# A change to a kernel

A Trainium2 kernel in raw Bass. Each change is traced through the code before it is run; then its result is given, and at the end why.

## The inputs

The reference program's inputs, by name, type and shape:

~~~text
L0_attn_x: float32 [1, 2048, 128]
L0_attn_W_disp: float32 [128, 256]
L0_attn_W_val: float32 [128, 128]
L0_attn_rel_pos_emb: float32 [64, 16]
L0_attn_W_strain: float32 [16, 16]
L0_attn_W_pos: float32 [16, 16]
L0_attn_W_bond: float32 [16, 1]
L0_attn_W_dmg: float32 [16, 16]
L0_attn_b_dmg: float32 [16]
L0_attn_W_dmg_out: float32 [16, 1]
L0_attn_b_dmg_out: float32 [1]
L0_attn_W_cproj: float32 [128, 128]
L0_ffn_m1: float32 [128, 64]
L0_ffn_m2: float32 [64, 8, 64]
L0_ffn_mb: float32 [8, 64]
L0_ffn_w1: float32 [128, 8, 64]
L0_ffn_w2: float32 [64, 8, 128]
L0_ffn_b2: float32 [128]
L1_attn_in_proj_w: float32 [512, 128]
L1_attn_out_proj_w: float32 [128, 256]
L1_attn_conv_w_f: float32 [256, 4]
L1_attn_conv_b_f: float32 [256]
L1_attn_x_proj_w_f: float32 [40, 256]
L1_attn_dt_proj_w_f: float32 [256, 8]
L1_attn_dt_proj_b_f: float32 [256]
L1_attn_A_log_f: float32 [256, 16]
L1_attn_D_f: float32 [256]
L1_attn_conv_w_r: float32 [256, 4]
L1_attn_conv_b_r: float32 [256]
L1_attn_x_proj_w_r: float32 [40, 256]
L1_attn_dt_proj_w_r: float32 [256, 8]
L1_attn_dt_proj_b_r: float32 [256]
L1_attn_A_log_r: float32 [256, 16]
L1_attn_D_r: float32 [256]
L1_ffn_Wg: float32 [128, 128]
L1_ffn_bg: float32 [128]
L1_ffn_We: float32 [8, 128, 128]
L1_ffn_be: float32 [8, 128]
L2_attn_in_proj_w: float32 [384, 128]
L2_attn_in_proj_b: float32 [384]
L2_attn_out_proj_w: float32 [128, 128]
L2_attn_out_proj_b: float32 [128]
L2_attn_Qp_w: float32 [64, 128]
L2_attn_Qp_b: float32 [64]
L2_attn_Kp_w: float32 [64, 128]
L2_attn_Kp_b: float32 [64]
L2_attn_Vp_w: float32 [128, 128]
L2_attn_Vp_b: float32 [128]
L2_attn_lam: float32 []
L2_attn_ff1_w: float32 [512, 128]
L2_attn_ff1_b: float32 [512]
L2_attn_ff2_w: float32 [128, 512]
L2_attn_ff2_b: float32 [128]
L2_attn_ln1_g: float32 [128]
L2_attn_ln1_b: float32 [128]
L2_attn_ln2_g: float32 [128]
L2_attn_ln2_b: float32 [128]
L2_ffn_w1_w: float32 [512, 128]
L2_ffn_w1_s: float32 [512]
L2_ffn_w2_w: float32 [512, 128]
L2_ffn_w2_s: float32 [512]
L2_ffn_h1_w: float32 [512, 512]
L2_ffn_h1_s: float32 [512]
L2_ffn_h2_w: float32 [512, 512]
L2_ffn_h2_s: float32 [512]
L2_ffn_w3_w: float32 [128, 512]
L2_ffn_w3_s: float32 [128]
L3_attn_w_qkv: float32 [384, 128]
L3_attn_w_o: float32 [128, 128]
L3_ffn_w_gate: int32 [384, 128]
L3_ffn_w_up: int32 [384, 128]
L3_ffn_w_down: int32 [128, 384]
~~~

## The kernel

This version passes the check below. Parts that the changes do not touch are left out, as marked.

~~~python
from contextlib import ExitStack
import concourse.bass as bass
from concourse import mybir
P = 128
T = 2048
TB = T // P
C = 128
CH = 512
NCH = T // CH
F32 = mybir.dt.float32
BF16 = mybir.dt.bfloat16
I32 = mybir.dt.int32
# ... lines 13 to 32 left out
    def sb(self, name, shape, dt=F32):
        return self.ctx.enter_context(self.nc.sbuf_tensor(f"{self.tag}_{name}", shape, dt))
# ... lines 35 to 62 left out
def layernorm_transpose(nc, g, tag, load=None, src=None, affine=None, natural=None, transposed=True):
    src = g.X if src is None else src
    with ExitStack() as ctx:
# ... lines 66 to 74 left out
        norm_ready, tr_ready, ht_ready = r.sem("norm_ready"), r.sem("tr_ready"), r.sem("ht_ready")
        scale_ready, norm_act = r.sem("scale_ready"), r.sem("norm_act_ready")
        nm = r.sb("minus_mean", [P, TB])
        loads = r.sem("weights_loaded")
        with nc.Block() as block:
            @block.sync
            def _(sp):
                if load is not None:
                    n = load(sp, loads)
                    sp.wait_ge(loads, 16 * n)
            @block.vector
            def _(dve):
                step = Steps(dve, steps)
                for b in range(TB):
                    last = dve.bn_stats(st[:, b, :], src[:, b, :])
                step(last)
                for b in range(TB):
                    last = dve.bn_aggr(mv[:, b, :], st[:, b, :])
                step(last)
                step(dve.tensor_scalar(ve[:, :], mv[:, :, 1], 1.0e-5, None, ALU.add))
                dve.nop().then_inc(var_ready, 1)
                dve.wait_ge(std_ready, 1)
                step(dve.reciprocal(rs[:, :], sd[:, :]))
                step(dve.tensor_tensor(tmp[:, :], rs[:, :], rs[:, :], ALU.mult))
                step(dve.tensor_tensor(tmp[:, :], tmp[:, :], ve[:, :], ALU.mult))
                step(dve.tensor_scalar(tmp[:, :], tmp[:, :], -0.5, 1.5, ALU.mult, ALU.add))
                step(dve.tensor_tensor(rs[:, :], rs[:, :], tmp[:, :], ALU.mult))
                dve.scalar_tensor_tensor(nm[:, :], mv[:, :, 0], -1.0, rs[:, :], ALU.mult, ALU.mult).then_inc(scale_ready, 1)
                plain = affine is None
                for b in range(0, TB, 2):
                    ins = dve.tensor_scalar(xn[:, b, :], src[:, b, :], mv[:, b, 0:1], rs[:, b:b + 1], ALU.subtract, ALU.mult)
                    if plain:
                        ins.then_inc(norm_ready, 1)
                if not plain:
                    step(ins)
                    dve.wait_ge(norm_act, TB // 2)
                    step(dve.tensor_tensor(xn[:, :, :], xn[:, :, :], affine[0].unsqueeze(1).broadcast_to([P, TB, C]), ALU.mult))
                    dve.tensor_tensor(xn[:, :, :], xn[:, :, :], affine[1].unsqueeze(1).broadcast_to([P, TB, C]), ALU.add).then_inc(norm_ready, TB // 2)
                for q in range(1, NCH if transposed else 1, 2):
                    dve.wait_ge(tr_ready, q + 1)
                    dve.tensor_copy(g.hT[:, q * CH:(q + 1) * CH], g.ps[:, q * CH:(q + 1) * CH]).then_inc(ht_ready, 1)
            @block.scalar
            def _(act):
                act.wait_ge(var_ready, 1)
                act.activation(sd[:, :], ve[:, :], ACT.Sqrt).then_inc(std_ready, 1)
                act.wait_ge(scale_ready, 1)
                for b in range(1, TB, 2):
                    act.activation(xn[:, b, :], src[:, b, :], ACT.Identity, bias=nm[:, b:b + 1], scale=rs[:, b:b + 1]).then_inc(norm_act, 1)
                for q in range(0, NCH if transposed else 0, 2):
                    act.wait_ge(tr_ready, q + 1)
                    act.copy(g.hT[:, q * CH:(q + 1) * CH], g.ps[:, q * CH:(q + 1) * CH]).then_inc(ht_ready, 1)
            @block.tensor
            def _(pe):
                for b in range(TB if transposed else 0):
                    pe.wait_ge(norm_ready if b % 2 == 0 or affine is not None else norm_act, b // 2 + 1 if affine is None else TB // 2)
                    last = pe.transpose(g.ps[:, b * P:(b + 1) * P], xn[:, b, :], g.ident[:, :])
                    if b % 4 == 3:
                        last.then_inc(tr_ready, 1)
def bond_attention(nc, g, I):
    NH, HS, BD, W = 16, 8, 16, 64
    HH = P // BD
    PAD = W
    UB = 2 * W
    NPH = 2 * NCH
    GPP = W // 16
    TPG = 8
    TPP = GPP * TPG
    NT = NPH * TPP
    ND, NP_, NBT = 4, 4, 4
    ON_DVE = ((4, 5, 6, 7), (3, 4, 5, 6, 7))
    RING = (4, 5, 6)
    VB = 7
    with ExitStack() as ctx:
        r = Room(nc, ctx, "l0a")
        A = r.sb("A", [P, 2, 2, PAD + T])
        atb = r.sb("a_of_t", [P, 2, CH])
        wbs = r.sb("reducers", [P, 2, 4, 32])
        wc4 = r.sb("wcomb", [C, 2, 2, P])
        wv = r.sb("wv", [C, C])
        wc = r.sb("wc", [C, C])
# ... lines 155 to 160 stand in the diff
        band = nc.dram_tensor("l0a_band", [2, 4, P, UB * HH], F32, kind="Internal").ap()
        band_zeroed = r.sem("band_zeroed")
        with ExitStack() as ctx2:
            r2 = Room(nc, ctx2, "l0w")
            wd = r2.sb("wd", [C, 2 * P])
            wdT = r2.sb("wdT", [P, 2, C])
            wrep = r2.sb("wrep", [P, 2, BD])
            wblk = r2.sb("wblk", [P, 2, P])
            wpos = r2.sb("wpos", [BD, BD])
            wposr = r2.sb("wposr", [BD, HH, BD])
            relT = r2.sb("relT", [BD, W])
            wo = r2.sb("wo", [P, 2])
            bm = r2.sb("bm", [P, HH])
            bdo = r2.sb("bdo", [P, 1])
            def load(sp, s):
                n = 0
                def ld(dst, src):
                    nonlocal n
                    n += 1
                    sp.dma_start(dst, src, allow_slow_non_contiguous=True).then_inc(s, 16)
                ld(wd[:, :], I["L0_attn_W_disp"])
                ld(wv[:, :], I["L0_attn_W_val"])
                ld(wc[:, :], I["L0_attn_W_cproj"])
                ld(wpos[:, :], I["L0_attn_W_pos"])
                ld(relT[:, :], I["L0_attn_rel_pos_embT"])
                def each_head(dst, src):
                    ld(dst, src.unsqueeze(0).broadcast_to([HH, *src.shape]))
                each_head(wrep[:, 0, :], I["L0_attn_W_dmg"])
                each_head(wrep[:, 1, :], I["L0_attn_W_strain"])
                each_head(wo[:, 0:1], I["L0_attn_W_dmg_out"])
                each_head(wo[:, 1:2], I["L0_attn_W_bond"])
                each_head(bd[:, :], I["L0_attn_b_dmg"].rearrange("(a b) -> a b", b=1))
                ld(bdo[:, :], I["L0_attn_b_dmg_out"].rearrange("(a b) -> a b", b=1).broadcast_to([P, 1]))
                return n
            sel, zr = r2.sem("mask_steps"), r2.sem("zeroed")
            with nc.Block() as block:
                @block.vector
                def _(dve):
                    dve.memset(zero[:, :], 0.0).then_inc(zr, 1)
                    dve.memset(wbs[:, :, :, :], 0.0)
                    dve.memset(A[:, :, :, 0:PAD], 0.0)
                    dve.memset(V[:, :, :, HS:HS + 1], 1.0)
                    dve.memset(VS[:, :, :, HS:HS + 1], 1.0)
                    dve.memset(VS[0:W, 0, :, 0:HS], 0.0)
                @block.gpsimd
                def _(pool):
                    pool.memset(bm[:, :], 1.0).then_inc(sel, 1)
                    pool.wait_ge(sel, 1)
                    pool.affine_select(out=bm[:, :], in_=bm[:, :], compare_op=ALU.is_ge, fill=0.0, base=0,
                                       pattern=[[-BD, HH]], channel_multiplier=1).then_inc(sel, 1)
                    pool.wait_ge(sel, 2)
                    pool.affine_select(out=bm[:, :], in_=bm[:, :], compare_op=ALU.is_ge, fill=0.0, base=BD - 1,
                                       pattern=[[BD, HH]], channel_multiplier=-1)
                @block.sync
                def _(sp):
                    sp.wait_ge(zr, 1)
                    for par in range(2):
                        for b in range(4):
                            sp.dma_start(band[par, b], zero[:, :]).then_inc(band_zeroed, 16)
            layernorm_transpose(nc, g, "ln0", load)
            built, tr_ps, tr_sb = r2.sem("blocks_built"), r2.sem("wd_transposed"), r2.sem("wdT_copied")
            comb, comb_sb, pos_ps = r2.sem("weights_combined"), r2.sem("weights_copied"), r2.sem("pos_in_psum")
            with nc.Block() as block:
                @block.tensor
                def _(pe):
                    for hf in range(2):
                        mm = pe.transpose(g.ps[:, hf * P:(hf + 1) * P], wd[:, hf * P:(hf + 1) * P], g.ident[:, :])
                    mm.then_inc(tr_ps, 1)
                    pe.wait_ge(built, 1)
                    pe.matmul(g.ps[:, 2 * CH:2 * CH + W], wposr[:, :, :].rearrange("k h c -> k (h c)"), relT[:, :],
                              start=True, stop=True).then_inc(pos_ps, 1)
                    pe.wait_ge(tr_sb, 1)
                    for hf in range(2):
                        for k in range(2):
                            n = 2 * hf + k
                            mm = pe.matmul(g.ps[:, CH + n * P:CH + (n + 1) * P], wdT[:, hf, :], wblk[:, k, :], start=True, stop=True)
                    mm.then_inc(comb, 1)
                @block.vector
                def _(dve):
                    for k in range(2):
                        dve.tensor_tensor(wblk[:, k, :].rearrange("p (h c) -> p h c", c=BD),
                                          wrep[:, k, :].unsqueeze(1).broadcast_to([P, HH, BD]),
                                          bm[:, :].unsqueeze(2).broadcast_to([P, HH, BD]), ALU.mult)
                    dve.tensor_copy(wposr[:, :, :], wpos[:, :].unsqueeze(1).broadcast_to([BD, HH, BD])).then_inc(built, 1)
                    dve.wait_ge(tr_ps, 1)
                    dve.tensor_copy(wdT[:, :, :].rearrange("p h c -> p (h c)"), g.ps[:, 0:2 * P]).then_inc(tr_sb, 1)
                    for k in range(2):
# ... lines 248 to 253 stand in the diff
                    dve.tensor_copy(wc4[:, :, :, :].rearrange("c a b m -> c (a b m)"), g.ps[:, CH:2 * CH])
        dd = r.sb("diff_dve", [P, ND, 4, CH])
        dp = r.sb("diff_pool", [P, NP_, 4, CH])
        th = r.sb("tanh", [P, 2, CH])
        L = r.sb("logits", [P, 2 * GPP, CH])
        E = r.sb("exps", [P, 4, W, HH])
        mx = r.sb("maxima", [P, 4, HH])
        bn = r.sb("band_rows", [P, 4, UB, HH])
        bt = r.sb("band_transposed", [P, NBT, 4, P])
        O = r.sb("o", [P, 4, C])
        OT = r.sb("oT", [C, CH])
        rs = r.sb("inverse_sums", [P, 4, HH])
        diff_dve, diff_pool = r.sem("diff_dve"), r.sem("diff_pool")
        gelu_done, reduced = r.sem("gelu_done"), r.sem("reduced")
        tanh_done, logit_done = r.sem("tanh_done"), r.sem("logit_done")
        at_ready, atb_ready = r.sem("a_of_t_in_psum"), r.sem("a_of_t_in_sbuf")
        filled, emptied = r.sem("ring_filled"), r.sem("ring_emptied")
        maxd, expd = r.sem("max_done"), r.sem("exp_done")
        raw, masked = r.sem("first_block_copied"), r.sem("first_block_masked")
        written, loaded = r.sem("band_written"), [r.sem("band_loaded%d" % b) for b in range(4)]
        v_ps, inv, o_done = r.sem("values_in_psum"), r.sem("sums_inverted"), r.sem("o_done")
        ot_ps, ot_sb, y_ps, x_done = r.sem("oT_in_psum"), r.sem("oT_copied"), r.sem("y_in_psum"), r.sem("x_added")
        AQ, LB, BU = 4, 4, 8
        uses = {}
        def use(*key):
            return uses.setdefault(key, len(uses))
        def bank(n):
            return g.ps[:, n * CH:(n + 1) * CH]
        on_dve = [s for s in range(NT) if s % TPG in ON_DVE[s // TPG % 2]]
        on_pool = [s for s in range(NT) if s % TPG not in ON_DVE[s // TPG % 2]]
        turn_dve = {s: i for i, s in enumerate(on_dve)}
        turn_pool = {s: i for i, s in enumerate(on_pool)}
        assert GPP % 2 == 0
        def slot(s):
            if s in turn_dve:
                return dd[:, turn_dve[s] % ND, :, :], diff_dve, turn_dve[s]
            return dp[:, turn_pool[s] % NP_, :, :], diff_pool, turn_pool[s]
        def place(s):
            p, rest = divmod(s, TPP)
            dg, rest = divmod(rest, TPG)
            k, n = divmod(rest, 4)
            return p, p // 2, p % 2, dg, k, n
        def window(s):
            p, q, hf, dg, k, n = place(s)
            first = A[:, hf, k, q * CH + 16 * dg + n + 1:q * CH + 16 * dg + n + 2]
            return bass.AP(first.tensor, first.offset, [list(first.ap[0]), [4, 4], [1, CH]])
        with nc.Block() as block:
            @block.tensor
            def _(pe):
                def claim(*key):
                    u = use(*key)
                    if u >= len(RING):
                        pe.wait_ge(emptied, u - len(RING) + 1)
                    return bank(RING[u % len(RING)])
                def a_rows(q, hf, k):
                    out = claim("a", q, hf, k)
                    pe.matmul(out, wc4[:, hf, k, :], g.hT[:, q * CH:(q + 1) * CH], start=True, stop=True).then_inc(filled, 1)
                def values_rows(q, shifted):
                    out = claim("v", q, shifted)
                    for b in range(4):
                        t0 = (4 * q + b) * P - (W if shifted else 0)
                        o = out[:, b * P:(b + 1) * P]
                        if t0 < 0:
                            mm = pe.matmul(o[W:P, :], g.hT[:, 0:W], wv[:, :], start=True, stop=True)
                        else:
                            mm = pe.matmul(o, g.hT[:, t0:t0 + P], wv[:, :], start=True, stop=True)
                    mm.then_inc(filled, 1)
                def logits_transpose(p, b):
                    out = claim("l", p, b)
                    pe.wait_ge(logit_done, GPP * (p + 1))
                    for dg in range(GPP):
                        mm = pe.transpose(out[:, dg * P:(dg + 1) * P], L[:, p % 2 * GPP + dg, b * P:(b + 1) * P], g.ident[:, :])
                    mm.then_inc(filled, 1)
                def band_transpose(p, i):
                    b, hq = divmod(i, 2)
                    out = claim("b", p, i)
                    pe.wait_ge(loaded[b], 16 * (p + 1))
                    for h in range(4):
                        mm = pe.transpose(out[:, h * P:(h + 1) * P], bn[:, b, :, 4 * hq + h], g.ident[:, :])
                    mm.then_inc(filled, 1)
                def values(p, i):
                    q, hf = divmod(p, 2)
                    b, hq = divmod(i, 2)
                    pe.wait_ge(emptied, use("b", p, i) + 1)
                    if i == 0 and p > 0:
                        pe.wait_ge(o_done, p)
                        if hf == 0:
                            pe.wait_ge(x_done, q)
                    for h in range(4):
                        col = (b * HH + 4 * hq + h) * (HS + 1)
                        for s in range(2):
                            v = VS if s == 0 else V
                            mm = pe.matmul(g.ps[s * W:(s + 1) * W, VB * CH + col:VB * CH + col + HS + 1],
                                           bt[:, i % NBT, h, s * W:(s + 1) * W], v[:, 4 * q + b, hf * HH + 4 * hq + h, :],
                                           start=True, stop=True)
                    mm.then_inc(v_ps, 1)
                def o_transpose(q):
                    pe.wait_ge(o_done, 2 * q + 2)
                    for b in range(4):
                        mm = pe.transpose(g.ps[:, VB * CH + b * P:VB * CH + (b + 1) * P], O[:, b, :], g.ident[:, :])
                    mm.then_inc(ot_ps, 1)
                def project(q):
                    pe.wait_ge(ot_sb, q + 1)
                    for b in range(4):
                        mm = pe.matmul(g.ps[:, VB * CH + b * P:VB * CH + (b + 1) * P], OT[:, b * P:(b + 1) * P], wc[:, :],
                                       start=True, stop=True)
                    mm.then_inc(y_ps, 1)
                def tail(w, off):
                    q, hf = divmod(w, 2)
                    if w >= 2 and off < 4:
                        band_transpose(w - 2, 4 + off)
                    if w >= 2 and 1 <= off <= 8:
                        values(w - 2, off - 1)
                    if 1 <= w <= NPH and 5 <= off <= 8:
                        logits_transpose(w - 1, off - 5)
                    if w >= 2 and off == 14 and hf == 1:
                        o_transpose(q - 1)
                    if w < NPH and off == 15 and hf == 1 and q + 1 < NCH:
                        for n in range(AQ):
                            a_rows(q + 1, n // 2, n % 2)
                    if w < NPH and off == 17 and hf == 0:
                        values_rows(q, 0)
                        values_rows(q, 1)
                    if w >= 2 and off == 20 and hf == 1:
                        project(q - 1)
                    if 1 <= w <= NPH and off >= 28:
                        band_transpose(w - 1, off - 28)
                for n in range(AQ):
                    a_rows(0, n // 2, n % 2)
                for s in range(NT):
                    p, q, hf, dg, k, n = place(s)
                    ge, _, _ = slot(s)
                    pe.wait_ge(gelu_done, s + 1)
                    if n == 0 and s >= TPG:
                        pe.wait_ge(tanh_done if k == 0 else logit_done, s // TPG)
                    for c in range(4):
                        mm = pe.matmul(g.ps[32 * c:32 * c + 32, (2 + k) * CH:(3 + k) * CH], wbs[:, k, n, :], ge[:, c, :],
                                       start=(n == 0), stop=(n == 3))
                    mm.then_inc(reduced, 1)
                    tail(p, s % TPP)
                for w in range(NPH, NPH + 2):
                    for off in range(TPP):
                        tail(w, off)
            @block.vector
            def _(dve):
                def a_copy(q, hf, k):
                    u = use("a", q, hf, k)
                    dve.wait_ge(filled, u + 1)
                    dve.tensor_copy(A[:, hf, k, PAD + q * CH:PAD + (q + 1) * CH], bank(RING[u % len(RING)])).then_inc(emptied, 1)
                def values_copy(q, shifted):
                    u = use("v", q, shifted)
                    dve.wait_ge(filled, u + 1)
                    src = bank(RING[u % len(RING)]).rearrange("p (b h e) -> p b h e", b=4, e=HS)
                    if shifted and q == 0:
                        dve.tensor_copy(VS[:, 1:4, :, 0:HS], src[:, 1:4, :, :])
                        dve.tensor_copy(VS[W:P, 0, :, 0:HS], src[W:P, 0, :, :]).then_inc(emptied, 1)
                    else:
                        dve.tensor_copy((VS if shifted else V)[:, 4 * q:4 * q + 4, :, 0:HS], src).then_inc(emptied, 1)
# ... lines 412 to 428 stand in the diff
                        dve.wait_ge(filled, use("l", p - 2, LB - 1) + 1)
                    dve.wait_ge(tanh_done, gi + 1)
                    dve.wait_ge(reduced, TPG * (gi + 1))
                    dve.scalar_tensor_tensor(L[:, gi % (2 * GPP), :], th[:, gi % 2, :], -5.0, bank(3), ALU.mult,
                                             ALU.add).then_inc(logit_done, 1)
                def subtract_max(p, b):
                    u = use("l", p, b)
                    dve.wait_ge(filled, u + 1)
                    if b == 0 and p >= 1:
                        dve.wait_ge(written, 32 * p)
                    raw_l = bank(RING[u % len(RING)]).rearrange("p (d h) -> p d h", h=HH)
                    if p // 2 == 0 and b == 0:
                        dve.tensor_copy(E[:, 0, :, :], raw_l).then_inc(raw, 1)
                        dve.wait_ge(masked, p + 1)
                        raw_l = E[:, 0, :, :]
                    dve.tensor_reduce(mx[:, b, :], raw_l.rearrange("p d h -> p h d"), AX, ALU.max).then_inc(maxd, 1)
                    dve.wait_ge(maxd, LB * p + b + 1)
                    dve.tensor_tensor(E[:, b, :, :], raw_l, mx[:, b, :].unsqueeze(1).broadcast_to([P, W, HH]),
                                      ALU.subtract).then_inc(emptied, 1)
                def band_copy(p, i):
                    u = use("b", p, i)
                    dve.wait_ge(filled, u + 1)
                    if BU * p + i >= NBT:
                        dve.wait_ge(v_ps, BU * p + i - NBT + 1)
                    dve.tensor_copy(bt[:, i % NBT, :, :].rearrange("p h t -> p (h t)"), bank(RING[u % len(RING)])).then_inc(emptied, 1)
                def normalise(p):
                    q, hf = divmod(p, 2)
                    dve.wait_ge(v_ps, BU * (p + 1))
                    if hf == 0 and q:
                        dve.wait_ge(ot_ps, q)
                    vp = g.ps[:, VB * CH:VB * CH + 4 * HH * (HS + 1)].rearrange("p (b h e) -> p b h e", b=4, e=HS + 1)
                    dve.reciprocal(rs[:, :, :], vp[:, :, :, HS:HS + 1].rearrange("p b h e -> p b (h e)")).then_inc(inv, 1)
                    dve.wait_ge(inv, p + 1)
                    dve.tensor_tensor(O[:, :, hf * W:(hf + 1) * W].rearrange("p b (h e) -> p b h e", e=HS), vp[:, :, :, 0:HS],
                                      rs[:, :, :].unsqueeze(3).broadcast_to([P, 4, HH, HS]), ALU.mult).then_inc(o_done, 1)
                def o_copy(q):
                    dve.wait_ge(ot_ps, q + 1)
                    if q:
                        dve.wait_ge(y_ps, q)
                    dve.tensor_copy(OT[:, :], bank(VB)).then_inc(ot_sb, 1)
                def add(q):
                    dve.wait_ge(y_ps, q + 1)
                    x = g.X[:, 4 * q:4 * q + 4, :].rearrange("p b c -> p (b c)")
                    dve.tensor_tensor(x, x, bank(VB), ALU.add).then_inc(x_done, 1)
                def tail(w, off):
                    q, hf = divmod(w, 2)
                    if off % TPG == 5 and 0 < w * GPP + off // TPG <= NT // TPG:
                        logits(w * GPP + off // TPG - 1)
                    if w >= 2 and 4 <= off < 12:
                        band_copy(w - 2, off - 4)
                    if 1 <= w <= NPH and 13 <= off <= 16:
                        subtract_max(w - 1, off - 13)
                    if w >= 2 and off == 16:
                        normalise(w - 2)
                    if w >= 2 and off == 22 and hf == 1:
                        o_copy(q - 1)
# ... lines 485 to 492 stand in the diff
                    if w >= 2 and off == 28 and hf == 1:
# ... lines 494 to 500 stand in the diff
                        a_of_t(p)
                    tail(p, s % TPP)
                    if s not in turn_dve:
                        continue
                    out, _, i = slot(s)
                    if s % TPP == ON_DVE[0][0]:
                        dve.wait_ge(at_ready, p + 1)
                    if i >= ND:
                        dve.wait_ge(reduced, on_dve[i - ND] + 1)
                    src = window(s)
                    if k == 0:
                        dve.tensor_tensor(out, src, bank(0).unsqueeze(1).broadcast_to([P, 4, CH]), ALU.subtract).then_inc(diff_dve, 1)
                        continue
                    for c in range(4):
                        d = 16 * dg + 4 * c + n
                        ins = dve.scalar_tensor_tensor(out[:, c, :], src[:, c, :], pos[:, d:d + 1], bank(1), ALU.add, ALU.subtract)
                    ins.then_inc(diff_dve, 1)
                for w in range(NPH, NPH + 2):
                    for off in range(TPP):
                        tail(w, off)
            @block.gpsimd
            def _(pool):
                for s in range(NT):
                    p, q, hf, dg, k, n = place(s)
                    if s % TPP == 5 and 1 <= p <= 2:
                        pool.wait_ge(raw, p)
                        pool.affine_select(out=E[:, 0, :, :], in_=E[:, 0, :, :], compare_op=ALU.is_ge, fill=NEG,
                                           base=1 - W, pattern=[[1, W], [0, HH]], channel_multiplier=1).then_inc(masked, 1)
                    if s in turn_dve:
                        continue
                    out, _, i = slot(s)
                    if s % TPP == 0:
                        pool.wait_ge(atb_ready, p + 1)
                    if i >= NP_:
                        pool.wait_ge(reduced, on_pool[i - NP_] + 1)
                    pool.tensor_tensor(out, window(s), atb[:, p % 2, :].unsqueeze(1).broadcast_to([P, 4, CH]),
                                       ALU.subtract).then_inc(diff_pool, 1)
            @block.scalar
            def _(act):
# ... lines 540 to 547 stand in the diff
                        gi = s // TPG
                        act.wait_ge(reduced, TPG * gi + 4)
                        if gi >= 2:
                            act.wait_ge(logit_done, gi - 1)
                        act.activation(th[:, gi % 2, :], bank(2), ACT.Tanh, bias=hb[:, :], scale=0.5).then_inc(tanh_done, 1)
                    ge, sem, i = slot(s)
                    act.wait_ge(sem, i + 1)
                    act.activation(ge, ge, ACT.Gelu).then_inc(gelu_done, 1)
                exps(NPH - 1)
            @block.sync
            def _(sp):
                sp.wait_ge(band_zeroed, 16 * 8)
                for p in range(NPH):
                    sp.wait_ge(expd, p + 1)
                    if p >= 2:
                        for b in range(4):
                            sp.wait_ge(loaded[b], 16 * (p - 1))
                    for s in range(2):
                        dst = bass.AP(band.tensor, (p % 2 * 4 * P + s * W) * UB * HH + HH,
                                      [[(UB + 1) * HH, W], [P * UB * HH, 4], [1, W * HH]])
                        sp.dma_start(dst, E[s * W:(s + 1) * W, :, :, :].rearrange("p b d h -> p b (d h)")).then_inc(written, 16)
                    sp.wait_ge(written, 32 * (p + 1))
                    for b in range(4):
                        if p >= 1:
                            sp.wait_ge(filled, use("b", p - 1, 2 * b + 1) + 1)
                        sp.dma_start(bn[:, b, :, :].rearrange("p u h -> p (u h)"), band[p % 2, b]).then_inc(loaded[b], 16)
                for b in range(4):
                    sp.wait_ge(loaded[b], 16 * NPH)
def masked_ffn(nc, g, I):
    D1, D2, DL = 8, 64, 64
    DF = D1 * D2
    KC = DF // P
    with ExitStack() as ctx:
        r = Room(nc, ctx, "l0f")
        m1 = r.sb("m1", [C, DL])
        m2 = r.sb("m2", [DL + 1, DF])
        w1 = r.sb("w1", [C, DF])
        w2 = r.sb("w2", [P, KC, C])
        b2 = r.sb("b2", [P, C])
        pri = r.sb("pri", [P, D2])
        lr = r.sb("lr", [DL + 1, T])
        def load(sp, s):
            sp.dma_start(m1[:, :], I["L0_ffn_m1"]).then_inc(s, 16)
            sp.dma_start(m2[0:DL, :], I["L0_ffn_m2"].rearrange("l x y -> l (x y)")).then_inc(s, 16)
            sp.dma_start(m2[DL:DL + 1, :], I["L0_ffn_mb"].rearrange("(a x) y -> a (x y)", a=1)).then_inc(s, 16)
            sp.dma_start(w1[:, :], I["L0_ffn_w1"].rearrange("d x y -> d (x y)")).then_inc(s, 16)
            sp.dma_start(w2[:, :, :], I["L0_ffn_w2T"].rearrange("x y c -> (x y) c").rearrange("(k p) c -> p k c", p=P)).then_inc(s, 16)
            sp.dma_start(b2[:, :], I["L0_ffn_b2"].rearrange("(a c) -> a c", a=1).broadcast_to([P, C])).then_inc(s, 16)
            return 6
        layernorm_transpose(nc, g, "ln1", load)
        mx = r.sb("mx", [P, 2, D1])
        px = r.sb("px", [P, 2, D1])
        eq = r.sb("eq", [P, 2, DF])
        pr = r.sb("pr", [P, 2, DF])
        mid = r.sb("mid", [P, 2, DF])
        midT = r.sb("midT", [P, 2, DF])
        lr_ps, lr_sb, const, steps = r.sem("lr_in_psum"), r.sem("lr_copied"), r.sem("const_ready"), r.sem("steps")
        lgt, up, hot, tied, act_ready = r.sem("logits_in_psum"), r.sem("mid_in_psum"), r.sem("equal_found"), r.sem("priority_ready"), r.sem("mid_masked")
        tr, mt, yps, xad, eqd = r.sem("mid_transposed"), r.sem("midT_copied"), r.sem("y_in_psum"), r.sem("x_added"), r.sem("logits_read")
        xb = r.sem("x_biased")
        with nc.Block() as block:
            @block.gpsimd
            def _(pool):
                pool.iota(pri[:, :], [[-1, D2]], base=D2, channel_multiplier=0, allow_small_or_imprecise_dtypes=True).then_inc(const, 1)
                pool.tensor_tensor(g.X[:, :, :], g.X[:, :, :], b2[:, :].unsqueeze(1).broadcast_to([P, TB, C]), ALU.add).then_inc(xb, 1)
                pool.wait_ge(const, 2)
                for b in range(TB):
                    pool.wait_ge(hot, b + 1)
                    if b >= 2:
                        pool.wait_ge(act_ready, b - 1)
                    pool.tensor_tensor(pr[:, b % 2, :].rearrange("p (x y) -> p x y", x=D1), eq[:, b % 2, :].rearrange("p (x y) -> p x y", x=D1),
                                       pri[:, :].unsqueeze(1).broadcast_to([P, D1, D2]), ALU.mult).then_inc(tied, 1)
            @block.tensor
            def _(pe):
                for q in range(NCH):
                    mm = pe.matmul(g.ps[0:DL, q * CH:(q + 1) * CH], m1[:, :], g.hT[:, q * CH:(q + 1) * CH], start=True, stop=True)
                mm.then_inc(lr_ps, 1)
                pe.wait_ge(lr_sb, 1)
                pe.wait_ge(const, 2)
# ... lines 627 to 706 left out
def mamba(nc, g, I):
# ... lines 708 to 712 left out
    with ExitStack() as ctx:
# ... lines 714 to 721 left out
        Al = r.sb("A", [P, 2, HV, NS])
# ... lines 723 to 747 left out
        with ExitStack() as ctx1:
# ... lines 749 to 757 left out
            with nc.Block() as block:
# ... lines 759 to 788 left out
                def _(act):
# ... lines 790 to 804 left out
                    for i in range(2):
                        for h in range(HV):
# ... lines 807 to 810 left out
                            act.activation(dtx[:, i, h, :], g.ps[:, h * T:(h + 1) * T], ACT.Relu, bias=bdt[:, i, h:h + 1]).then_inc(asteps, 1)
                            act.activation(e[:, h, :], g.ps[:, h * T:(h + 1) * T], ACT.Abs, bias=bdt[:, i, h:h + 1]).then_inc(vcp, 1)
# ... lines 813 to 821 left out
                def _(dve):
# ... lines 823 to 827 left out
                    for n in range(2 * HV):
                        i, h = divmod(n, HV)
# ... lines 830 to 838 left out
                    for i in range(2):
# ... lines 840 to 842 left out
                        for h in range(HV):
# ... lines 844 to 846 left out
                            step(dve.scalar_tensor_tensor(u[:, h, :], u[:, h, :], 1.0, e[:, h, :], ALU.subtract, ALU.subtract))
                            step(dve.tensor_tensor(dt[:, i, h, :], dt[:, i, h, :], u[:, h, :], ALU.subtract))
# ... lines 849 to 858 left out
        with ExitStack() as ctx2:
# ... lines 860 to 869 left out
            def place(m):
                gr, rest = divmod(m, SPG)
                n, h = divmod(rest, HV)
# ... lines 873 to 960 left out
        with ExitStack() as ctx3:
# ... lines 962 to 964 left out
            with nc.Block() as block:
# ... lines 966 to 981 left out
                def _(act):
                    for n in range(HV * NCH):
                        act.wait_ge(zps, n + 1)
                        h, q = divmod(n, NCH)
                        act.activation(sz[:, h, q * CH:(q + 1) * CH], g.ps[:, n * CH:(n + 1) * CH], ACT.Silu).then_inc(szd, 1)
                @block.vector
                def _(dve):
                    for n in range(HV * NCH):
                        h, q = divmod(n, NCH)
# ... lines 991 to 996 left out
def gated_experts(nc, g, I):
    E = 8
    with ExitStack() as ctx:
# ... lines 1000 to 1026 left out
        with nc.Block() as block:
# ... lines 1028 to 1071 left out
            def _(dve):
# ... lines 1073 to 1081 left out
                dve.tensor_tensor(lg[:, :, :], lg[:, :, :], bc(mx[:, :]), ALU.subtract).then_inc(sub, 1)
# ... lines 1083 to 1100 left out
def head_attention(nc, g, tag, wqkv, bias, q_scale, k_scale, out_scale, O):
# ... lines 1102 to 1107 left out
    with ExitStack() as ctx:
# ... lines 1109 to 1121 left out
        def split_guard(dve, step, split):
            for p_ in range(3):
                step(dve.tensor_copy(mp[:, p_, :], mT[:, :]))
                if p_ < 2:
                    step(dve.tensor_tensor(mT[:, :], mT[:, :], mp[:, p_, :], ALU.subtract))
# ... lines 1127 to 1141 left out
        with ExitStack() as ctx1:
# ... lines 1143 to 1154 left out
            with nc.Block() as block:
# ... lines 1156 to 1185 left out
                def _(act):
                    for i, s in enumerate((q_scale, k_scale)):
                        act.wait_ge(qps, i + 1)
                        b = 0.0 if bias is None else bias[i]
                        act.activation(f32[:, i, :], g.ps[:, i * T:(i + 1) * T], ACT.Identity, bias=b, scale=s).then_inc(qcp, 1)
                    for n, (i, s) in enumerate(((1, k_scale), (0, q_scale))):
                        if n:
                            act.wait_ge(nps, 1)
                        b = 0.0 if bias is None else bias[i]
                        act.activation(sq[:, :], g.ps[:, i * T:(i + 1) * T], ACT.Square, bias=b, scale=s).then_inc(squared, 1)
# ... lines 1196 to 1198 left out
                def _(dve):
# ... lines 1200 to 1202 left out
                    for i in range(2):
                        dve.wait_ge(qcp, i + 1)
                        for q in range(NCH):
# ... lines 1206 to 1209 left out
                            for p_ in range(3):
                                step(dve.tensor_copy(pt[:, m % 2, p_, :], f32[:, i, cols]))
                                if p_ < 2:
                                    step(dve.tensor_tensor(f32[:, i, cols], f32[:, i, cols], pt[:, m % 2, p_, :], ALU.subtract))
# ... lines 1214 to 1228 left out
                    if bias is None:
                        dve.tensor_copy(vdst, vsrc).then_inc(vcp, 1)
                    else:
                        for b in range(TB):
                            ins = dve.tensor_tensor(Va[:, b, :, 0:HS], g.ps[:, b * P:(b + 1) * P].rearrange("p (h e) -> p h e", e=HS),
                                                    bias[2].rearrange("p (h e) -> p h e", e=HS), ALU.add)
                        ins.then_inc(vcp, 1)
                @block.sync
                def _(sp):
# ... lines 1238 to 1240 left out
                    for m in range(2 * NCH):
                        i, q = divmod(m, NCH)
# ... lines 1243 to 1313 left out
        with ExitStack() as ctx3:
# ... lines 1315 to 1332 left out
            with nc.Block() as block:
                @block.tensor
                def _(pe):
                    def slot_free(seg, turn):
                        before = seg * TURNS + turn - NST
                        s_, t_ = divmod(before, TURNS)
# ... lines 1339 to 1344 left out
                    def scores(n, j):
                        seg, kt = divmod(n, TB)
                        hg, qc = divmod(seg, NQ)
# ... lines 1348 to 1357 left out
                    def values(n, c):
                        seg, kt = divmod(n, TB)
# ... lines 1360 to 1378 left out
                    for n in range(NSEG * TB):
                        seg, kt = divmod(n + 1, TB)
# ... lines 1381 to 1401 left out
                def _(act):
                    with act.Fori(0, NSEG // 2) as pair:
                        for u in range(2 * TB):
                            odd, kt = divmod(u, TB)
# ... lines 1406 to 1412 left out
                def _(dve):
# ... lines 1414 to 1416 left out
                    def finish(seg, i, slot):
                        hg, qc = divmod(seg, NQ)
# ... lines 1419 to 1441 left out
def find_cut(nc, g, E, kk, Z, var, cut, need, general):
    ITERS, A = 6, TB // 2
    AIM = kk - 4.4
    SPREAD = 90.0
    with ExitStack() as ctx:
# ... lines 1447 to 1461 left out
        with nc.Block() as block:
            @block.scalar
            def _(act):
                act.activation(sd[:, :], var, ACT.Sqrt).then_inc(sdr, 1)
                with act.Fori(0, ITERS) as i:
                    for b in range(A, TB):
                        if b == A:
                            act.wait_ge(probe, i + 1)
                        if b >= A + 2:
                            act.wait_ge(counted, i * A + (b - A - 1))
                        act.activation(junka[:, b % 2, :], E[:, b, :], ACT.Sign, bias=nt[:, b:b + 1], accum_out=at[:, 1, b:b + 1]).then_inc(counted, 1)
                    act.wait_ge(counted, i * A + A)
            @block.vector
            def _(dve):
# ... lines 1476 to 1486 left out
                PER = 7 + A + 1 + 7 + 1 + 3 + 1 + 3
                with dve.Fori(0, ITERS) as i:
                    step.enter(i, PER)
                    step(dve.tensor_tensor(w[:, :, :], hi[:, :, :], lo[:, :, :], ALU.subtract))
                    step(dve.reciprocal(w[:, 1, :], w[:, 1, :]))
                    step(dve.scalar_tensor_tensor(w[:, 1, :], lo[:, 1, :], AIM, w[:, 1, :], ALU.subtract, ALU.mult))
                    step(dve.tensor_scalar(w[:, 1, :], w[:, 1, :], -0.2, -0.8, ALU.min, ALU.max))
                    step(dve.tensor_tensor(w[:, 0, :], w[:, 0, :], w[:, 1, :], ALU.mult))
                    step(dve.tensor_tensor(at[:, 0, :], lo[:, 0, :], w[:, 0, :], ALU.subtract))
                    step(dve.tensor_scalar(nt[:, :], at[:, 0, :], -1.0, None, ALU.mult))
                    dve.sem_inc(probe, 1)
                    for b in range(A):
                        step(dve.tensor_scalar(junk[:, b % 2, :], E[:, b, :], at[:, 0, b:b + 1], 0.0, ALU.is_ge, ALU.add, accum_out=at[:, 1, b:b + 1]))
                    dve.wait_ge(counted, i * A + A)
                    step(dve.tensor_scalar(at[:, 1, A:TB], at[:, 1, A:TB], 0.5, T * 0.5, ALU.mult, ALU.add))
# ... lines 1502 to 1509 left out
                    for end, sign in ((lo, 1.0), (hi, -1.0)):
                        if sign < 0:
                            step(dve.tensor_scalar(u[:, :], u[:, :], -1.0, 1.0, ALU.mult, ALU.add))
                        step(dve.tensor_tensor(d[:, :, :], at[:, :, :], end[:, :, :], ALU.subtract))
# ... lines 1514 to 1516 left out
                for b in range(A, TB):
                    step(dve.tensor_scalar(junk[:, b % 2, :], E[:, b, :], cut[:, b:b + 1], 0.0, ALU.is_ge, ALU.add, accum_out=at[:, 1, b:b + 1]))
                step(dve.tensor_scalar(need[:, A:TB], at[:, 1, A:TB], -1.0, float(kk), ALU.mult, ALU.add))
# ... lines 1520 to 1546 left out
def keep_by_bisection(dve, steps, E, kk, room, kept):
    ITERS = 31
# ... lines 1549 to 1570 left out
    for b in range(TB):
        e = E[:, b, :]
        step(dve.tensor_scalar(rank[:, :], e, hi[:, b:b + 1], None, ALU.is_ge))
        step(dve.scalar_tensor_tensor(tie[:, :], e, lo[:, b:b + 1], rank[:, :], ALU.is_ge, ALU.subtract))
# ... lines 1575 to 1579 left out
def dual_attention(nc, g, I):
# ... lines 1581 to 1583 left out
    with ExitStack() as ctx:
# ... lines 1585 to 1666 left out
        with ExitStack() as ctx1:
# ... lines 1668 to 1678 left out
            with ExitStack() as ctx2:
# ... lines 1680 to 1684 left out
                with nc.Block() as block:
# ... lines 1686 to 1712 left out
                    def _(act):
                        for i, s in enumerate((R ** -0.5, 1.0)):
                            act.wait_ge(qps, i + 1)
                            act.activation(qk[0:R, i, :], g.ps[0:R, i * T:(i + 1) * T], ACT.Identity, bias=bp[:, i:i + 1], scale=s).then_inc(qcp, 1)
                        for b in range(TB):
                            act.wait_ge(mxd, b + 1)
                            half = (b + 1) % 2
                            act.activation(E[:, b, :], g.ps[:, half * T:(half + 1) * T], ACT.Exp, bias=mx[:, b:b + 1],
# ... lines 1721 to 1742 left out
            with ExitStack() as ctx3:
# ... lines 1744 to 1753 left out
                with nc.Block() as block:
                    @block.tensor
                    def _(pe):
# ... lines 1757 to 1764 left out
                        def turn(n):
                            q, kt = divmod(n, TB)
# ... lines 1767 to 1774 left out
                        def weigh(n):
                            q, kt = divmod(n, TB)
# ... lines 1777 to 1790 left out
                    def _(pool):
                        flag = pool.value_load(general[0:1, 0:1], min_val=0, max_val=1)
                        with pool.If(flag < 1):
                            for b in range(TB):
                                pool.wait_ge(found, b + 1)
                                pool.tensor_tensor(E[:, b, :], E[:, b, :], rest[:, b % 2, :], ALU.subtract).then_inc(kept, 1)
                    @block.scalar
                    def _(act):
# ... lines 1799 to 1801 left out
                        for q in range(NCH):
                            for kt in range(TB):
# ... lines 1804 to 1810 left out
                                if kt % 4 == 3:
# ... lines 1812 to 1815 left out
                                    act.activation(junk[:, :], E[:, b, :], ACT.Identity, accum_out=ssum[:, b:b + 1]).then_inc(summed, 1)
# ... lines 1817 to 1837 left out
        with ExitStack() as ctx4:
# ... lines 1839 to 1853 left out
            with nc.Block() as block:
# ... lines 1855 to 1871 left out
                def _(act):
                    for n in range(K * NCH):
                        m, q = n % K, n // K
                        act.wait_ge(fps, n + 1)
                        act.activation(hb[:, m, q * CH:(q + 1) * CH], g.ps[:, (n % 4) * CH:(n % 4 + 1) * CH], ACT.Relu, bias=b1[:, m:m + 1]).then_inc(rel, 1)
# ... lines 1877 to 1890 left out
def ternary_ffn(nc, g, I):
    H = 512
    K = H // P
    with ExitStack() as ctx:
# ... lines 1895 to 1920 left out
        with nc.Block() as block:
# ... lines 1922 to 1957 left out
            def _(act):
# ... lines 1959 to 1963 left out
                for i in range(2 * N1):
                    layer, n = divmod(i, N1)
# ... lines 1966 to 2052 left out
    S = T
# ... lines 2054 to 2098 left out
def build_program(nc, I, out, layers=LAYERS):
# ... lines 2100 to 2131 left out
    I = {k[3:]: nc.dram_tensor(k, a.shape, mybir.dt.from_np(a.dtype), kind="ExternalInput").ap() for k, a in arrays.items()}
# ... lines 2133 to 2136 left out
~~~

## The check

Each version is built for the chip and then run in the instruction-level simulator with its race detector on. The run must end, and the outputs must be finite and agree with the reference within bounds. A version can fail by a data race, a semaphore race, a deadlock, NaN or inf, wrong values, a read of memory that it has not written, or a refusal by the build. The simulator fills memory that was never written with NaN and refuses most reads of bytes that still belong to an earlier tile.

## Change 1, to the kernel above

~~~diff
--- before.py
+++ after.py
@@ -155,6 +155,7 @@
         pos = r.sb("pos", [P, W])
         bd = r.sb("bd", [P, 1])
         hb = r.sb("half_bdo", [P, 1])
+        nbd = r.sb("minus_bd", [P, 1])
         V = r.sb("val", [P, TB, NH, HS + 1])
         VS = r.sb("val_shifted", [P, TB, NH, HS + 1])
         zero = r.sb("zero", [P, HH * UB])
@@ -248,6 +249,7 @@
                         for n in range(4):
                             dve.tensor_scalar(wbs[:, k, n, 8 * n:8 * n + 8], bm[:, :], wo[:, k:k + 1], None, ALU.mult)
                     dve.tensor_scalar(hb[:, :], bdo[:, :], 0.5, None, ALU.mult)
+                    dve.tensor_scalar(nbd[:, :], bd[:, :], -1.0, None, ALU.mult)
                     dve.wait_ge(pos_ps, 1)
                     dve.tensor_copy(pos[:, :], g.ps[:, 2 * CH:2 * CH + W])
                     dve.wait_ge(comb, 1)
@@ -412,17 +414,11 @@
                 def a_of_t(p):
                     q, hf = divmod(p, 2)
                     at = slice(PAD + q * CH, PAD + (q + 1) * CH)
+                    dve.wait_ge(emptied, use("a", q, 1, 1) + 1)
                     if p:
                         dve.wait_ge(diff_dve, turn_dve[p * TPP + 4])
                     dve.tensor_scalar(bank(0), A[:, hf, 0, at], bd[:, :], None, ALU.subtract)
                     dve.tensor_copy(bank(1), A[:, hf, 1, at]).then_inc(at_ready, 1)
-                def a_of_t_sbuf(p):
-                    q, hf = divmod(p, 2)
-                    dve.wait_ge(emptied, use("a", q, 1, 1) + 1)
-                    if p >= 2:
-                        dve.wait_ge(diff_pool, turn_pool[(p - 1) * TPP])
-                    dve.tensor_scalar(atb[:, p % 2, :], A[:, hf, 0, PAD + q * CH:PAD + (q + 1) * CH], bd[:, :], None,
-                                      ALU.subtract).then_inc(atb_ready, 1)
                 def logits(gi):
                     p = gi // GPP
                     if p >= 2 and gi % GPP == 0:
@@ -485,8 +481,6 @@
                     if w < NPH and off == 23 and hf == 1 and q + 1 < NCH:
                         for n in range(AQ):
                             a_copy(q + 1, n // 2, n % 2)
-                    if w + 1 < NPH and off == 24:
-                        a_of_t_sbuf(w + 1)
                     if w < NPH and off == 25 and hf == 0:
                         values_copy(q, 0)
                         values_copy(q, 1)
@@ -494,7 +488,6 @@
                         add(q - 1)
                 for n in range(AQ):
                     a_copy(0, n // 2, n % 2)
-                a_of_t_sbuf(0)
                 for s in range(NT):
                     p, q, hf, dg, k, n = place(s)
                     if s % TPP == 0:
@@ -540,8 +533,18 @@
                 def exps(p):
                     act.wait_ge(emptied, use("l", p, LB - 1) + 1)
                     act.activation(E[:, :, :, :], E[:, :, :, :], ACT.Exp).then_inc(expd, 1)
+                def a_of_t_sbuf(p):
+                    q, hf = divmod(p, 2)
+                    act.wait_ge(emptied, use("a", q, 1, 1) + 1)
+                    if p >= 2:
+                        act.wait_ge(diff_pool, turn_pool[(p - 1) * TPP])
+                    act.activation(atb[:, p % 2, :], A[:, hf, 0, PAD + q * CH:PAD + (q + 1) * CH], ACT.Identity,
+                                   bias=nbd[:, :]).then_inc(atb_ready, 1)
+                a_of_t_sbuf(0)
                 for s in range(NT):
                     p, q, hf, dg, k, n = place(s)
+                    if p + 1 < NPH and s % TPP == 26:
+                        a_of_t_sbuf(p + 1)
                     if s % TPP == 18 and p >= 1:
                         exps(p - 1)
                     if s % TPG == 6:
~~~

### Trace

1. The diff, hunk by hunk.
   - Hunk 1 adds `nbd`, a [P, 1] fp32 SBUF tensor in room `r`.
   - Hunk 2 adds a DVE `tensor_scalar` writing `nbd = bd * -1.0` after `hb`, in the weight-building block.
   - Hunk 3 adds a wait on `emptied` to `a_of_t`. It removes the DVE `a_of_t_sbuf`, which waited on `emptied` and `diff_pool`, read `A` and `bd`, wrote `atb` and incremented `atb_ready`.
   - Hunks 4 and 5 remove its DVE calls: off 24 of each phase but the last, and the one before the loop.
   - Hunk 6 adds `a_of_t_sbuf` on ACT as an Identity activation with `bias=nbd[:, :]`. It is called once before the loop and then at `s % TPP == 26`.

2. `nbd`: who writes it before ACT reads it? `bd` is loaded by `each_head(bd[:, :], ...)` inside the layernorm block, where the sync engine waits `sp.wait_ge(loads, 16 * n)`. The next block's DVE reads it for `nbd`, and ACT reads `nbd` only in the block after that. `hb` takes the same route from the adjacent DVE line to ACT's Tanh bias. `nbd` belongs to `r`, not to the closing `r2`, so its bytes stay allocated. The neighbouring DVE instructions touch `hb` and `pos`, so neither conflicts. Growth is 4 bytes per partition plus any padding.

3. Operands. The input is `A[:, hf, 0, ...]`, [128, 512] fp32 in SBUF. The output `atb[:, p % 2, :]` has the same shape in SBUF, and the bias is [128, 1] fp32. The Trainium skill (ScalarE page) gives `func(scale * in + bias)` with a per-partition pointer bias, the affine being one fused multiply-add with one rounding. With scale 1 this is `A - bd` rounded once, since negating `bd` is exact. The same page puts cheap filler such as identity in every table set, with a budget of 1 ULP. The value matches the removed subtraction to within what the check can see.

4. Constants: GPP = 4, TPG = 8, TPP = 32, NPH = 8, NT = 256. Ring uses are numbered by the PE function, traced first: a(0) takes 0..3, v(0) 4..5, l(0) 6..9, a(1) 10..13, b(0) 14..21, l(1) 22..25, v(1) 26..27. The DVE evacuates in that order: a(0); v(0) at w=0 off 25; l(0) at w=1 off 13..16; a(1) at w=1 off 23; b(0) at w=2 off 4..11. ACT is traced after PE, so its `use("a", q, 1, 1)` calls find existing keys and add none.

5. Can ACT read `A` before it is written? For p=0 ACT waits `emptied` >= 4, and the printed increments of `emptied` all come from DVE evacuations; the first four are the a(0) copies. For p=2 it waits >= 14, and the first 14 evacuations include a(1). A total count of 14 cannot be reached with one of those missing. For p=1 the threshold is 4 again, right because q is still 0. For p=7, q is 3, and its copies are made at w=5 off 23. Each q's copies fill a separate column range, so no later DVE write lands in what ACT reads. Closed by `act.wait_ge(emptied, use("a", q, 1, 1) + 1)`.

6. Pool also reads `A` through `window(s)`, and used to be ordered after the DVE by a DVE `atb_ready`. Does that order survive? Pool tiles have s % 8 in 0..3, so k = 0. The last column a window can reach is q*512 + 48 + 3 + 1 + 12 + 511 = q*512 + 575, which is the end of the current q after PAD = 64. ACT waits for all four a(q) copies before it increments `atb_ready`, and Pool waits `atb_ready, p + 1` at s % 32 == 0, a Pool tile in every phase. The order passes DVE to ACT to Pool. Earlier q columns were covered by earlier, smaller counts.

7. Overwriting `atb`: the call in phase p writes half (p+1) % 2, last read by Pool in phase p-1. With its argument p+1 it waits `diff_pool >= turn_pool[p * 32]`, the number of Pool tiles before phase p. For argument 2 that is `turn_pool[32]`: phase 0 has Pool tiles 0..3, 8..10, 16..19, 24..26, so 14. All phase 0 reads are then complete. Arguments 0 and 1 write the two halves for the first time. While ACT writes, Pool may read only the other half for phase p.

8. Does the DVE lose a needed wait? The removed routine was the DVE's wait on `emptied` before rereading `A`. `a_of_t` now has `dve.wait_ge(emptied, use("a", q, 1, 1) + 1)` ahead of both reads. At s=0 four copies precede it in DVE order; at s=64 all fourteen precede it. DVE windows for a phase start at s % 32 == 4, after `a_of_t(p)`. Between off 23 and the phase end the DVE windows read only the old q. The lost `diff_pool` wait protected `atb`, which the DVE no longer touches; `dp` is written by Pool under `reduced`. Banks 0 and 1 keep their `diff_dve` guard.

9. Could ACT's new waits close a cycle? Before the loop ACT waits for four a copies, which need PE `a_rows(0)` and the DVE, neither of which needs GELU there. The claim for use 3 needs `emptied` >= 1, given by the first copy. `a_of_t` and DVE tiles come afterwards in the DVE order, without harm.

10. Middle trip: p=1, ACT at s = 58 waits `emptied` >= 14. It has already done GELU for s = 55, DVE tile off 23, which needed that tile's `diff_dve`. The DVE issues that tile after `tail(1, 23)`, which holds the four a(1) copies, so the 14th evacuation precedes something ACT has already waited for. For even p the count was met earlier. The `diff_pool` threshold is likewise of tiles ACT has already activated. Last trip: p=6, s = 218 makes argument 7; `p + 1 < NPH` stops p=7. That gives eight increments of `atb_ready` (1 + 7), and Pool's last wait is for 8.

11. Pool at the next phase's tile 0 needs the increment issued ahead of ACT's GELU 26. ACT does not need that Pool tile to get there, so no loop forms. The PE's need for `gelu_done` 27 is delayed only by one activation.

12. Semaphores: `atb_ready` now has ACT as its only producer and Pool as its waiter. `emptied` keeps one producer engine; ACT already waits on it in `exps`. `diff_pool` has only Pool increments and ACT already waits on it. No wait can be met by two engines' increments.

13. Nothing found. The riskiest new access is Pool's read of `A` now ordered only through ACT; it is closed by ACT's `emptied` wait before its `atb_ready` increment. The forecast is that the version passes.

Verdict before the run: it passes the check (chance of passing: 95 in 100).

### Result

The version passed the check. It also gave the right result on a Trainium2 chip.

## Why change 1 passed

A near version failed with a data race:

~~~text
RaceCondition: Single-core race (core 0)
READ(l0a_A) without proper synchronization with prior op WRITE(l0a_A) which is DVE instruction #75, but this READ is only synchronized with DVE instructions through #74.
Prior Instruction I-2931 : DVE TensorCopy wait:S[l0a_ring_filled]>=2 out=[dt.float32@l0a_A_set+2176:[[8448, 128], [1, 512]]] in=[dt.float32@ps_set+2560:[[4096, 128], [1, 512]]]  update:S[l0a_ring_emptied]++1
Current Instruction I-2937 : DVE TensorCopy out=[dt.float32@ps_set+512:[[4096, 128], [1, 512]]] in=[dt.float32@l0a_A_set+2176:[[8448, 128], [1, 512]]]  update:S[l0a_a_of_t_in_psum]++1
~~~

From that version to this one:

~~~diff
--- before.py
+++ after.py
@@ -415,4 +415,5 @@
                     q, hf = divmod(p, 2)
                     at = slice(PAD + q * CH, PAD + (q + 1) * CH)
+                    dve.wait_ge(emptied, use("a", q, 1, 1) + 1)
                     if p:
                         dve.wait_ge(diff_dve, turn_dve[p * TPP + 4])
~~~

The easiest place to break is inside the DVE, not across engines. `a_copy` writes `A` and `a_of_t` reads it back on the same queue. The removed `a_of_t_sbuf` carried the DVE's `emptied` wait ahead of `a_of_t`.

The near version lacks only `dve.wait_ge(emptied, use("a", q, 1, 1) + 1)`. Its message names I-2931, the copy waiting `ring_filled` >= 2, which writes `A` from element 2176 = 2112 + 64 (hf 0, k 1). I-2937 reads that range into PSUM at 512, bank 1. That is `dve.tensor_copy(bank(1), A[:, hf, 1, at])` at p = 0.

The rule comes from the message, and the Trainium skill's VectorE page agrees: program order on the DVE does not by itself make a read after write safe. Here the wait is for 3 + 1 = 4, so all four a(0) copies have completed; for q = 1 it is 13 + 1 = 14.

The moved work holds too. ACT waits on the same count before reading `A`, on `diff_pool` before reusing a half of `atb`, and Pool waits for `atb_ready` before it reads either. This version also gave the right result on the chip; the near version on a chip is not run.

The trace in hindsight. Step 8 decided it: it saw that the removed routine held the DVE's wait before rereading `A`, and that the new line restores it ahead of both reads. It did not state the same-engine rule that makes the line necessary, and step 13 ranked Pool's read of `A` as riskiest, while the near version's run points at the DVE's own read. The recounts agree: uses 0..3 and 10..13, 14 Pool tiles in phase 0, last window column 575, eight `atb_ready` increments. The pass bears out the absence of a deadlock argued in steps 9 to 11, and the chip run the activation's values in step 3.

To carry over. When a routine moves from one engine to another, list the waits it carried for later instructions of its old engine, same-engine rereads on VectorE included, and check that each is restored before the next read.
